# A change to a kernel

A Trainium2 kernel in raw Bass. Each change is traced through the code before it is run; then its result is given, and at the end why.

## The inputs

From the reference program:

~~~python
kernel_name = 'mk_adaln_d1_jaxref_r8_71baa8'
_drawn_inputs = setup_inputs
def setup_inputs(seed: int=0):
    np.random.seed(seed)
    _w = jnp.asarray
    def _L0_attn_setup():
        import jax, jax.numpy as jnp
        import numpy as np
        HIDDEN = 256
        KEY = 256
        EPS = 1e-05
        key = jax.random.key(seed)
        k1, k2, k3 = jax.random.split(key, 3)
        B, S = (4, 256)
        x = jax.random.normal(k1, (B, S, HIDDEN), dtype=jnp.float32)
        bq = 1.0 / np.sqrt(HIDDEN)
        qkv = jax.random.uniform(k2, (HIDDEN, KEY * 3), minval=-bq, maxval=bq, dtype=jnp.float32)
        bo = 1.0 / np.sqrt(KEY)
        o_proj = jax.random.uniform(k3, (KEY, HIDDEN), minval=-bo, maxval=bo, dtype=jnp.float32)
        gamma = jnp.ones((HIDDEN,), dtype=jnp.float32)
        beta = jnp.zeros((HIDDEN,), dtype=jnp.float32)
        return {'x': x, 'qkv': qkv, 'o_proj': o_proj, 'gamma': gamma, 'beta': beta}
    _L0_attn_in = _L0_attn_setup()
    def _L0_ffn_setup():
        import jax, jax.numpy as jnp
        import numpy as np
        TOP_K = 4
        key = jax.random.key(seed)
        ks = jax.random.split(key, 8)
        B, S, D, E, H, HS = (2, 256, 256, 16, 128, 512)
        scaled = lambda k, shape, fan: jax.random.normal(k, shape, jnp.float32) * fan ** (-0.5)
        return {'x': jax.random.normal(ks[0], (B, S, D), jnp.float32), 'w_router': scaled(ks[1], (D, E), D), 'we1': scaled(ks[2], (E, D, H), D), 'we3': scaled(ks[3], (E, D, H), D), 'we2': scaled(ks[4], (E, H, D), H), 'ws1': scaled(ks[5], (D, HS), D), 'ws3': scaled(ks[6], (D, HS), D), 'ws2': scaled(ks[7], (HS, D), HS)}
    _L0_ffn_in = _L0_ffn_setup()
    _L0_c = _w((lambda *s: np.random.randn(*s).astype(np.float32) * 0.05)(2, 256))
    _L0_wmod = _w((lambda *s: np.random.randn(*s).astype(np.float32) * 0.05)(256, 6 * 256) * 256 ** (-0.5))
    _d = {'L0_attn_x': _L0_attn_in['x'], 'L0_attn_qkv': _L0_attn_in['qkv'], 'L0_attn_o_proj': _L0_attn_in['o_proj'], 'L0_attn_gamma': _L0_attn_in['gamma'], 'L0_attn_beta': _L0_attn_in['beta'], 'L0_ffn_w_router': _L0_ffn_in['w_router'], 'L0_ffn_we1': _L0_ffn_in['we1'], 'L0_ffn_we3': _L0_ffn_in['we3'], 'L0_ffn_we2': _L0_ffn_in['we2'], 'L0_ffn_ws1': _L0_ffn_in['ws1'], 'L0_ffn_ws3': _L0_ffn_in['ws3'], 'L0_ffn_ws2': _L0_ffn_in['ws2'], 'L0_c': _L0_c, 'L0_wmod': _L0_wmod}
    _x0 = _d['L0_attn_x']
    _d['L0_attn_x'] = jax.random.normal(jax.random.fold_in(jax.random.key(seed), 1), (2, 1024, 256), dtype=_x0.dtype)
    del _x0
    return _d
def setup_inputs(seed=0):
    import zlib
    import numpy as np
    out = dict(_drawn_inputs(seed))
    spreads = {'L0_attn_gamma': (1.0, 0.6), 'L0_attn_beta': (0.0, 0.8)}
    factors = {'L0_attn_qkv': 5.127,
     'L0_attn_o_proj': 5.288,
     'L0_ffn_w_router': 3.585,
     'L0_ffn_we1': 3.366,
     'L0_ffn_we3': 3.273,
     'L0_ffn_we2': 3.227,
     'L0_ffn_ws1': 7.321,
     'L0_ffn_ws3': 6.899,
     'L0_ffn_ws2': 6.845}
    for name, (base, spread) in spreads.items():
        noise = np.random.default_rng([zlib.crc32(name.encode()), seed]).standard_normal(out[name].shape)
        drawn = base * np.exp(spread * noise) if base else spread * noise
        out[name] = jnp.asarray(drawn.astype(out[name].dtype))
    for name, factor in factors.items():
        out[name] = (out[name] * factor).astype(out[name].dtype)
    return out
~~~

## The kernel

This version passes the check below. Parts that the changes do not touch are left out, as marked.

~~~python
from contextlib import ExitStack
import concourse.bass as bass
from concourse import mybir
F32 = mybir.dt.float32
F32R = mybir.dt.float32r
I32 = mybir.dt.int32
U32 = mybir.dt.uint32
ALU = mybir.AluOpType
ACT = mybir.ActivationFunctionType
AX = mybir.AxisListType
PE_ENGINE, SP_ENGINE, DVE_ENGINE = mybir.EngineType.PE, mybir.EngineType.SP, mybir.EngineType.DVE
P = 128
D = 256
DC = D // P
B, S = 2, 1024
T = B * S
NT = S // P
TILES = B * NT
# ... lines 19 to 22 left out
SH = HS // H
EX = SH + E
TB = 512
NB = T // TB
BT = TB // P
# ... lines 28 to 39 left out
ORDER = (0, 1, 2, 3, 4, 5, 8, 6, 9, 7, 10, 11, 12, 13, 14, 15)
AT = tuple(ORDER.index(tile) for tile in range(TILES))
# ... lines 42 to 52 left out
NPAIR = NTL // 2
UNITS_SH = NB * SH
RING = 4
Y_ROWS = T * (TOPK + 1) + 2 * RING * P
LOADS = ((7, 12), (0, 4), (4, 7), (12, 16))
LOAD_OF = {e: n for n, (first, end) in enumerate(LOADS) for e in range(first, end)}
def tiles_of(n):
    return range(1 if n == NPAIR - 1 else 2)
def loads_of(n):
    return sum(len(tiles_of(m)) for m in range(n % RING, n + 1, RING))
def products(n):
    return sum(1 + len(tiles_of(m)) for m in range(n + 1))
OWN = 6
RINGED = NPAIR - OWN
def own_loads():
    return sum(len(tiles_of(n)) for n in range(RINGED, NPAIR))
OWN_BEHIND = {5 + 3 * m: RINGED + m for m in range(OWN)}
# ... lines 70 to 75 stand in the diff
def end_of_place(k, b):
    if k < TOPK - 1 or GROUP_OF[b] == NG - 1:
        return k
    return TOPK + GROUP_OF[b]
ADDED_AHEAD = {NPAIR - 3: NB - 1, NPAIR - 2: 0, NPAIR - 1: 1}
def slot_of(tile):
    if tile < NT:
        return tile
    return tile if tile < NT + BT else tile - NT - BT
UNITS_OF = [index // BT + 1 for index in (index_of(t) for t in range(TILES))]
UNITS = sum(UNITS_OF)
def units_of(t):
    first, i = sum(UNITS_OF[:t]), index_of(t)
# ... lines 89 to 92 left out
def token_runs():
    runs = []
    for t, tile in enumerate(ORDER):
# ... lines 96 to 114 left out
for _group in (g for s in range(FIRST, LAST + 2) for g in norms_of(s)):
    _count = len(set(POWERS.values())) + 1
# ... lines 117 to 120 left out
UNITS_FIRST = 12
QUERY_FIRST = {1: 3, 2: 3, 3: 1}
def adaln_block(nc, x, qkv, o_proj, gamma, beta, w_router, we1, we3, we2, ws1, ws3, ws2, c_in, wmod, out):
# ... lines 124 to 126 left out
    with ctx:
# ... lines 128 to 133 left out
        def at(name, where, shape, dt=F32):
            return nc.alloc_sbuf_tensor_at(name, list(shape), dt, offset=ORIGIN + 4 * where)
# ... lines 136 to 159 left out
        rows_c = at("rows_c", SCR + 512, [B * DC, P])
        rows_gb = at("rows_gb", SCR + 640, [2 * DC, P])
        mask_raw = at("mask_raw", SCR + 1280, [P, P])
        RP = A + 12800
        rpool = at("rpool", RP, [P, Bq + 17408 - RP], F32R)
        w_hi_r = at("w_hi_routed", Bq + 3072, [P, E, WX], F32R)
        act_g = at("act_g", Bq + 15360, [P, 2, TB])
        act_t = at("act_t", Bq + 15360, [P, TAIL, TB])
        act_kept = at("act_kept", C + 2048, [P, TB])
        gated = at("gated", Bq + 16384, [P, BT, D])
        def unit(n):
            if n < UNITS_FIRST:
                return 2 * (n % 2), act_g[:, n % 2, :]
            if n == UNITS_FIRST:
                return 0, act_kept[:]
            m = (n - UNITS_FIRST) % TAIL
            return (0, 2, 6)[m], act_t[:, m, :]
        def before_unit(n):
            if n < UNITS_FIRST:
                return n - 2
            return max(n - TAIL, UNITS_FIRST - 1)
        h2T_hi = at("h2T_hi", C, [P, NB, DC, TB], F32R)
        h2T_lo = at("h2T_lo", C + 4096, [P, NB, DC, TB], F32R)
        xT_hi = at("xT_hi", C, [P, 2, 2, DC, P], F32R)
        gT_hi = at("gT_hi", C + 1024, [P, 2, 2, P], F32R)
        r_silu = at("r_silu", C + 1536, [P, 2, 2, H])
        xT_lo = at("xT_lo", C + 4096, [P, 2, 2, DC, P], F32R)
        gT_lo = at("gT_lo", C + 5120, [P, 2, 2, P], F32R)
        r_g = at("r_g", C + 5632, [P, 2, 2, H])
        x1 = at("x1", X1, [P, TILES, D])
        hrow = at("hrow", HR, [P, TILES, ROW])
        hrow_i = hrow[:].bitcast(I32)
        empty = at("empty", HR + (TILES - 1) * ROW, [P, ROW])
        xs = at("xs", HR, [P, RING, 2, ROW])
        xs_own = [at(f"xs_own{n}", where, [P, ROW]) for n, where in enumerate(
# ... lines 195 to 198 left out
        y_in = [at(f"y_in{k}", where, [P, TILES, D]) for k, where in enumerate(
# ... lines 200 to 202 left out
        ident = sb("ident", [P, P])
# ... lines 204 to 255 left out
        def r_part(at_, n):
            return rpool[:, at_:at_ + n]
# ... lines 258 to 272 left out
        def vq(v0, q0, t):
            at = v_at(v0, ORDER[t])
            apart = q0 + t % 2 * D - at
            return r_part(at, 2 * apart).rearrange("p (two x) -> p two x", two=2)[:, :, 0:D]
# ... lines 277 to 283 left out
        ps = ctx.enter_context(nc.psum_tensor("ps", [P, 8, BANK], F32))
# ... lines 285 to 292 left out
        def pv_side(t, at_, n):
            bank = Y1 if t == TILES - 1 else 2 * (t % 2) + 1
            return ps[:, bank, at_:at_ + n]
# ... lines 296 to 300 left out
        s_out = sem("out_stored")
# ... lines 302 to 312 left out
        tl = {n: sem("t_" + n) for n in (
            "bn1", "stat1", "u", "h", "bn2", "stat2", "xlo", "negmax", "vqlo", "ptlo", "rinv", "x1", "bn3", "stat3",
# ... lines 315 to 333 left out
        s_ab, s_y, s_silu, s_g, s_gated, s_shared = (sem(n) for n in (
# ... lines 335 to 338 left out
        s_rxT, s_rxhi, s_rxlo, s_rgu, s_rsilu, s_rg, s_rgT, s_rghi, s_rglo, s_rdown, s_ry = (sem("r_" + n) for n in (
            "xT", "xhi", "xlo", "gate_up", "silu", "g", "gT", "ghi", "glo", "down", "y"))
        s_yin = [[sem(f"y_in{k}_{b}") for b in range(NB)] for k in (1, 2, 3)]
        s_mark_const, s_marks = sem("mark_const"), sem("marks")
        s_sum, s_scaled, s_done = sem("sums"), sem("rows_scaled"), sem("tiles_done")
        x_t = x.rearrange("b (i p) d -> b i p d", p=P)
        out_t = out.rearrange("b (i p) d -> (b i) p d", p=P)
        def load_routed(eng, first, end, sem_):
            for c in range(DC):
                rows = slice(c * P, (c + 1) * P)
                for w, to in ((we1, w1_at(c)), (we3, w3_at(c))):
                    eng.dma_start(w_raw_r[:, first:end, to:to + H],
# ... lines 351 to 365 left out
        def whole(b):
            return [m[:, b * BT:(b + 1) * BT, :] for m in y_in]
        block = ctx.enter_context(nc.Block())
        @block.sync
        def _(sp):
# ... lines 371 to 398 left out
            for c in range(DC):
                rows = slice(c * P, (c + 1) * P)
# ... lines 401 to 413 left out
            for n, (first, end) in enumerate(LOADS):
# ... lines 415 to 431 left out
            def load_rows(n, of, loaded):
                for i in tiles_of(n):
                    row = sp.snap(of[i], min_val=0, max_val=XG_ROWS - P)
                    sp.dma_start(rows_of(n)[i], xg[bass.ds(row, P), :]).then_inc(loaded, 16)
            for n in range(RINGED):
# ... lines 437 to 445 left out
                if n in OWN_BEHIND:
                    m = OWN_BEHIND[n]
                    sp.load(own_place, places[0:1, 2 * m:2 * m + 2])
                    if m == RINGED:
                        sp.wait_ge(s_y, UNITS_FIRST)
                        sp.wait_ge(s_shared, UNITS_FIRST // SH)
                    load_rows(m, own_place, s_own)
            for k in range(TOPK):
                for b in (3, 0, 1, 2) if k < TOPK - 1 else range(NB):
                    if b == 3 or k == TOPK - 1:
                        for r in range(RING):
                            sp.wait_ge(s_back[r], counts[end_of_place(k, b), r])
                    first = (1 + k) * T + b * TB
                    sp.dma_start(whole(b)[k], yb[first:first + TB, :].rearrange("(p t) d -> p t d", t=BT)
                                 ).then_inc(s_yin[max(k, 1) - 1][b], 16)
            for b in range(NB - 1):
# ... lines 462 to 474 stand in the diff
            nc.gpsimd.memset(ident[:], 1.0).then_inc(s_const, 1)
            nc.gpsimd.memset(mask_raw[:], 0.0).then_inc(s_const, 1)
            nc.gpsimd.memset(minus_half[:], -0.5).then_inc(s_const, 1)
            pool.wait_ge(s_const, 3)
            pool.wait_ge(s_eps, 1)
            nc.gpsimd.affine_select(out=ident[:], in_=ident[:], compare_op=ALU.is_equal, fill=0.0, base=0,
                                    pattern=[[-1, P]], channel_multiplier=1).then_inc(s_const, 1)
            nc.gpsimd.affine_select(out=mask_raw[:], in_=mask_raw[:], compare_op=ALU.is_ge, fill=MASKED,
                                    base=0, pattern=[[-1, P]], channel_multiplier=1).then_inc(s_const, 1)
            nc.gpsimd.memset(empty[:], 0.0).then_inc(s_empty, 1)
            def router_constants():
                nc.gpsimd.memset(ones[:], 1.0).then_inc(s_ones2, 1)
                nc.gpsimd.memset(earlier[:], 1.0).then_inc(s_ones2, 1)
# ... lines 488 to 506 left out
            def inverse_std(group):
                (n, t), count = group[0], POWERS[group[0]]
                norms, j = slice(n - 1, group[-1][0]), place_of(n, t)
# ... lines 510 to 513 left out
                nc.gpsimd.tensor_tensor(v, mv[:, norms, j, 1], eps[:].broadcast_to(wide), ALU.add).then_inc(s_veps, 1)
# ... lines 515 to 518 left out
            def mean_shift(n, t):
                j = place_of(n, t)
                inverted(pool, n, t)
                nc.gpsimd.tensor_scalar(shift[:, n - 1, t % 4:t % 4 + 1], mv[:, n - 1, j, 0:1],
                                        rstd[:, n - 1, j:j + 1], -1.0, ALU.mult, ALU.mult
                                        ).then_inc(tl[f"shift{n}"], 1)
            def residual(t):
# ... lines 526 to 528 left out
                mine = x1[:, ORDER[t], :]
                nc.gpsimd.tensor_tensor(mine, h[:, t % 2, :], mod_a[:, row_of(t), 2 * D:3 * D], ALU.mult
                                        ).then_inc(tl["rmul"], 1)
                done(pool, "rmul", t)
                nc.gpsimd.tensor_tensor(mine, mine, x_in[:, t % 4, :], ALU.add
# ... lines 534 to 547 left out
            for s in range(FIRST, LAST + 2):
                if -3 < s < 0:
                    residual(s + 3)
                for m, group in enumerate(norms_of(s)):
# ... lines 552 to 582 left out
        def _(act):
# ... lines 584 to 603 left out
            nc.scalar.activation(ident_r[:], ident[:], ACT.Copy).then_inc(s_constr, 1)
# ... lines 605 to 639 left out
            def silu_step(n):
# ... lines 641 to 644 left out
                elif n != UNITS_FIRST:
                    act.wait_ge(s_y, before_unit(n) + 1)
                if n == UNITS_FIRST + 1:
                    act.wait_ge(s_shared, UNITS_FIRST // SH)
# ... lines 649 to 652 left out
            def norm2(t):
# ... lines 654 to 657 left out
                nc.scalar.activation(hrow[:, t, 0:D], x1[:, ORDER[t], :], ACT.Identity, scale=rstd[:, 2, j:j + 1],
# ... lines 659 to 683 left out
            for s in range(FIRST, LAST + 1):
# ... lines 685 to 736 left out
                if 0 <= t < TILES:
# ... lines 738 to 747 left out
                    else:
                        nc.scalar.activation(vq(V_HI, Q_HI, t), ps[:, Y1, :].rearrange("p (two x) -> p two x", two=2),
# ... lines 750 to 759 left out
                if s - 1 in RANKED_AT and s < LAST:
                    router_exp(RANKED_AT.index(s - 1))
# ... lines 762 to 773 left out
            for n in range(2, UNITS_FIRST):
# ... lines 775 to 805 left out
            silu_step(UNITS_FIRST)
# ... lines 807 to 818 left out
            for n in range(UNITS_FIRST + 1, UNITS_SH):
                silu_step(n)
        @block.vector
        def _(dve):
# ... lines 823 to 826 left out
            def modulation1(b):
                dve.wait_ge(s_mod1_mm, b + 1)
                nc.vector.tensor_copy(mod_a[:, b, 0:D], ps[:, b, 0:D]).then_inc(s_mod1, 1)
                nc.vector.tensor_scalar(mod_a[:, b, D:2 * D], ps[:, b, D:2 * D], 1.0, None, ALU.add
                                        ).then_inc(s_mod1, 1)
            gates = [0]
            def gate(dst, src, tmp):
# ... lines 834 to 836 left out
                then(nc.vector.tensor_scalar(tmp, src, 0.0, 2.0, ALU.is_ge, ALU.mult))
                if src is not dst:
                    then(nc.vector.tensor_scalar(dst, src, -1.0, GATE_FLOOR, ALU.mult, ALU.max))
# ... lines 840 to 842 left out
                else:
                    dve.wait_ge(s_gt, gates[0])
                    then(nc.vector.scalar_tensor_tensor(out=dst, in0=dst, scalar=-1.0, in1=dst, op0=ALU.mult,
# ... lines 846 to 849 left out
                return nc.vector.scalar_tensor_tensor(out=dst, in0=tmp, scalar=-1.0, in1=dst, op0=ALU.add,
                                                      op1=ALU.mult)
# ... lines 852 to 860 left out
            def wvo_gate(b):
                dve.wait_ge(s_wvo_raw, 1)
                dve.wait_ge(s_ga, b + 1)
                for c in range(DC):
                    last = nc.vector.tensor_tensor(wT_sb[:, b, c, :], wT_sb[:, 2, c, :], mod_a[:, b, 2 * D:3 * D],
                                                   ALU.mult)
# ... lines 867 to 871 left out
            def modulation2():
                dve.wait_ge(s_cols_mm, 1)
                for half in range(2):
                    for c in range(DC):
                        src = ps[:, 4, (half * DC + c) * B:(half * DC + c + 1) * B]
                        last = nc.vector.tensor_scalar(mod_cols[:, :, half, c], src, float(half), None, ALU.add)
# ... lines 878 to 895 left out
            def vq_lo(t):
# ... lines 897 to 905 left out
                nc.vector.tensor_tensor(vq(V_LO, Q_LO, t), ps[:, Y1, :].rearrange("p (two x) -> p two x", two=2),
                                        vq(V_HI, Q_HI, t).bitcast(F32), ALU.subtract).then_inc(tl["vqlo"], 1)
            def norm2_lo(t):
                b, j = divmod(ORDER[t], BT)
                done(dve, "hhi", t)
                tok = slice(j * P, (j + 1) * P)
# ... lines 912 to 930 left out
            def route_choose(g):
                mine = lg[:, g % 2]
# ... lines 933 to 935 left out
                for t in range(BT):
                    link(nc.vector.max(top8[:, t, :], mine[:, t, :]))
                settle()
                nc.vector.tensor_tensor(cw[:], mine, top8[:, :, 0:1].broadcast_to(full), ALU.subtract
                                        ).then_inc(s_shifted, 1)
                fourth = top8[:, :, TOPK - 1:TOPK].broadcast_to(full)
                link(nc.vector.tensor_tensor(above[:], mine, fourth, ALU.is_gt))
                link(nc.vector.tensor_tensor(chosen[:], mine, fourth, ALU.is_equal))
                settle()
                link(nc.vector.tensor_reduce(need[:], above[:], AX.X, ALU.add))
                link(nc.vector.tensor_tensor_scan(flat(nth), flat(reset_e), flat(chosen), 0.0, ALU.mult, ALU.add))
                settle()
                link(nc.vector.tensor_scalar(need[:], need[:], -1.0, float(TOPK), ALU.mult, ALU.add))
# ... lines 949 to 951 left out
                link(nc.vector.tensor_tensor(chosen[:], chosen[:], nth[:], ALU.mult))
                settle()
                nc.vector.tensor_tensor(chosen[:], chosen[:], above[:], ALU.add).then_inc(s_chosen, 1)
            def route_count(g):
                dve.wait_ge(s_chosen, g + 1)
                link(nc.vector.tensor_tensor_scan(flat(nth), flat(reset_e), flat(chosen), 0.0, ALU.mult, ALU.add))
                link(nc.vector.tensor_reduce(in_group[:], chosen[:].rearrange("p t e -> p e t"), AX.X, ALU.add))
                settle()
                link(nc.vector.tensor_tensor(picked[:], nth[:], chosen[:], ALU.mult))
                nc.vector.tensor_tensor(carry[:, g + 1, :], carry[:, g, :], in_group[:, :, 0], ALU.add
                                        ).then_inc(s_carry, 1)
                dve.wait_ge(s_carry, g + 1)
            def rank_read(g):
# ... lines 965 to 968 left out
                nc.vector.tensor_tensor(above[:], src.rearrange("p (t e) -> p t e", e=E),
                                        region[:].rearrange("p (t e) -> p t e", t=1).broadcast_to(full), ALU.add
                                        ).then_inc(s_rank_read, 1)
            def route_slots(g):
                tiles = slice(g * BT, (g + 1) * BT)
                def end_of(m, i):
                    return m[:, tiles, D:ROW].rearrange("p t (e two) -> p t e two", two=2)[:, :, :, i]
                link(nc.vector.scalar_tensor_tensor(
                    out=end_of(hrow_i, 0), in0=nth[:], scalar=float(T),
                    in1=tok_at[:, tiles].rearrange("p (t e) -> p t e", e=1).broadcast_to(full),
                    op0=ALU.mult, op1=ALU.add))
                dve.wait_ge(s_rexp, g + 1)
                link(nc.vector.tensor_tensor(cw[:], cw[:], chosen[:], ALU.mult))
                settle()
                link(nc.vector.tensor_reduce(total[:], cw[:], AX.X, ALU.add))
                dve.wait_ge(s_rank_read, g + 1)
                for k in range(TOPK):
                    link(nc.vector.scalar_tensor_tensor(out=matched[:, k, :], in0=flat(picked), scalar=float(k + 1),
                                                        in1=flat(above), op0=ALU.is_equal, op1=ALU.mult))
# ... lines 988 to 990 left out
                link(nc.vector.scalar_tensor_tensor(out=end_of(hrow, 1), in0=cw[:], scalar=TOPK / (TOPK + 1.0),
                                                    in1=total[:].broadcast_to(full), op0=ALU.mult, op1=ALU.mult))
                settle()
                with nc.allow_low_precision(reason="whole numbers, one of each sum is not nought"):
                    nc.vector.tensor_reduce(slot_u[:, tiles, :].rearrange("p t k -> p k t"),
                                            matched[:].rearrange("p k (t e) -> p k t e", e=E), AX.X, ALU.add
                                            ).then_inc(s_slots, 1)
            def route_places():
# ... lines 999 to 1007 left out
                link(nc.vector.tensor_reduce(tiles_of.rearrange("p (e m) -> p e m", m=1), over[:], AX.X, ALU.add))
# ... lines 1009 to 1011 left out
                link(nc.vector.tensor_tensor_scan(upto, ones[:, 0:E], tiles_of, 0.0, ALU.mult, ALU.add))
# ... lines 1013 to 1018 left out
                link(nc.vector.tensor_reduce(tv[:, 0:1], past, AX.X, ALU.add))
                settle()
                link(nc.vector.tensor_tensor(a1, own, from_, ALU.mult))
                link(nc.vector.tensor_tensor(a2, own, count, ALU.mult))
                settle()
                link(nc.vector.tensor_reduce(tv[:, 1:2], a1, AX.X, ALU.add))
                link(nc.vector.tensor_reduce(tv[:, 2:3], a2, AX.X, ALU.add))
                settle()
                link(nc.vector.tensor_scalar(tv[:, 3:4], lane[:], tv[:, 1:2], float(P), ALU.subtract, ALU.mult))
# ... lines 1028 to 1031 left out
                link(nc.vector.tensor_scalar(tv[:, 7:8], tv[:, 6:7], 2.0, float(D), ALU.mult, ALU.add))
# ... lines 1033 to 1035 left out
                link(nc.vector.scalar_tensor_tensor(out=tv[:, 5:6], in0=tv[:, 0:1], scalar=float(CAP), in1=tv[:, 4:5],
                                                    op0=ALU.mult, op1=ALU.add))
                nc.vector.tensor_tensor(tv[:, 8:9], tv[:, 3:4], tv[:, 4:5], ALU.subtract).then_inc(s_tv, 1)
            def route_marks():
# ... lines 1040 to 1046 left out
                link(nc.vector.tensor_reduce(last_tile[:, TOPK:ENDS, :], begun_of, AX.X, ALU.add))
                settle()
                link(nc.vector.tensor_scalar(last_tile[:, TOPK:ENDS, 0], last_tile[:, TOPK:ENDS, 0],
                                             tb[:, 3, E - 1:E], None, ALU.add))
                settle()
                dve.wait_ge(s_mark_const, 1 + RING)
                for first, end in ((0, TOPK), (TOPK, ENDS)):
# ... lines 1054 to 1059 left out
                    link(nc.vector.tensor_reduce(passed[:, first:end, :],
                                                 begun.rearrange("p (k r n) -> p k r n", k=n, r=RING), AX.X, ALU.add))
                    settle()
                nc.vector.scalar_tensor_tensor(out=marks[:], in0=passed[:], scalar=32.0,
                                               in1=sent_all[:].broadcast_to((P, ENDS, RING)),
                                               op0=ALU.mult, op1=ALU.min).then_inc(s_marks, 1)
            def route_tables():
# ... lines 1067 to 1076 left out
                link(nc.vector.tensor_tensor(aside[:, 0, :], aside[:, 0, :], spare[:], ALU.mult))
# ... lines 1078 to 1086 left out
            def g_step(n):
                bank, whole = unit(n)
                dve.wait_ge(s_silu, n + 1)
                nc.vector.scalar_tensor_tensor(out=whole, in0=whole, scalar=1.0 / (TOPK + 1), in1=ps[:, bank + 1, :],
                                               op0=ALU.mult, op1=ALU.mult).then_inc(s_g, 1)
            def shared_out(b):
                dve.wait_ge(s_y, SH * (b + 1))
# ... lines 1094 to 1098 left out
                for i in range(2):
                    nc.vector.tensor_tensor(gated[:, i * BT // 2:(i + 1) * BT // 2, :],
                                            ps[:, 4 + i, :].rearrange("p (t d) -> p t d", d=D), gate_, ALU.mult
                                            ).then_inc(s_gated, 1)
                dve.wait_ge(s_gated, 2 * (b + 1))
                mine = x1[:, b * BT:(b + 1) * BT, :]
                done(dve, "z2", max(AT[b * BT:(b + 1) * BT]))
                nc.vector.tensor_tensor(mine, mine, gated[:], ALU.add).then_inc(s_shared, 1)
            sums = [0]
            def then(ins):
                sums[0] += 1
                ins.then_inc(s_sum, 1)
            def summed():
                dve.wait_ge(s_sum, sums[0])
            def add_place(b, k):
                y = whole(b)
                dve.wait_ge(s_yin[k - 1][b], 32 if k == 1 else 16)
                if k > 1:
                    summed()
                then(nc.vector.tensor_tensor(y[0], y[0], y[k], ALU.add))
            def gate_of(b, n):
                return gate_b[:, b * TB // S:b * TB // S + 1, :].broadcast_to((P, n, D))
            def scale(b):
                y = whole(b)[0]
                summed()
                nc.vector.tensor_tensor(y, y, gate_of(b, BT), ALU.mult).then_inc(s_scaled, 1)
            def finish(b):
                mine = x1[:, b * BT:(b + 1) * BT, :]
# ... lines 1127 to 1142 stand in the diff
                nc.vector.tensor_tensor(x1[:, ORDER[t], :], h[:, t % 2, :], mod_a[:, row_of(t), 2 * D:3 * D], ALU.mult
                                        ).then_inc(tl["rmul"], 1)
            def residual_added(t):
                done(dve, "rmul", t)
                nc.vector.tensor_tensor(x1[:, ORDER[t], :], x1[:, ORDER[t], :], x_in[:, t % 4, :], ALU.add
                                        ).then_inc(tl["resid"], 1)
            def stats1(a):
                dve.wait_ge(s_x[a % 4], (a // 4 + 1) * 16)
                stats(1, x_in[:, a % 4, :], a)
            def norm1_centred(c):
                done(dve, "stat1", c)
                done(dve, "resid", c - 2)
                done(dve, "xn", c - 2)
                if index_of(c) == 0:
                    dve.wait_ge(s_mod1, 2 * (row_of(c) + 1))
                nc.vector.scalar_tensor_tensor(out=h[:, c % 2, :], in0=x_in[:, c % 4, :],
                                               scalar=mv[:, 0, c % 4, 0:1], in1=mod_a[:, row_of(c), D:2 * D],
                                               op0=ALU.subtract, op1=ALU.mult).then_inc(tl["u"], 1)
            def norm1_scaled(c):
                inverted(dve, 1, c)
                done(dve, "u", c)
                nc.vector.scalar_tensor_tensor(out=h[:, c % 2, :], in0=h[:, c % 2, :],
                                               scalar=rstd[:, 0, c % 4:c % 4 + 1], in1=mod_a[:, row_of(c), 0:D],
                                               op0=ALU.mult, op1=ALU.add).then_inc(tl["h"], 1)
# ... lines 1167 to 1204 left out
            for s in range(0, LAST + 1):
# ... lines 1206 to 1232 left out
                if 0 <= t < TILES:
                    done(dve, "exp", t)
                    done(dve, "x1", t - 4)
# ... lines 1236 to 1242 left out
                if 0 <= t < TILES:
                    if t in RANKED_AT:
                        rank_read(RANKED_AT.index(t))
# ... lines 1246 to 1250 left out
                    nc.vector.scalar_tensor_tensor(out=x1[:, ORDER[t], :], in0=pv_out(t),
                                                   scalar=rinv[:, t % 4:t % 4 + 1], in1=x1[:, ORDER[t], :],
                                                   op0=ALU.mult, op1=ALU.add).then_inc(tl["x1"], 1)
# ... lines 1254 to 1257 left out
                if 0 <= t < TILES:
                    done(dve, "x1", t)
                    stats(3, x1[:, ORDER[t], :], t)
# ... lines 1261 to 1276 left out
                if s in RANKED_AT:
                    route_choose(RANKED_AT.index(s))
                if s in RANKED_AT:
                    route_count(RANKED_AT.index(s))
                if s - 1 in RANKED_AT:
                    route_slots(RANKED_AT.index(s - 1))
# ... lines 1283 to 1298 left out
            for n in range(SH, UNITS_FIRST):
# ... lines 1300 to 1334 left out
            def g_rows(n):
                dve.wait_ge(s_rsilu, n + 1)
                dve.wait_ge(s_kept, kept(n))
                of = slice(2 * n, 2 * n + len(tiles_of(n)))
                nc.vector.tensor_tensor(dest[:, of], ends[:, n, 0:len(tiles_of(n)), 0].bitcast(I32),
                                        aside[:, 0, of], ALU.max).then_inc(s_rg, 1)
                for i in tiles_of(n):
                    nc.vector.scalar_tensor_tensor(out=r_g[:, n % 2, i, :], in0=r_silu[:, n % 2, i, :],
                                                   scalar=ends[:, n, i, 1:2],
                                                   in1=ps[:, n % 2, i * D + H:(i + 1) * D], op0=ALU.mult,
                                                   op1=ALU.mult).then_inc(s_rg, 1)
            g_step(UNITS_FIRST)
            x_lo_rows(0)
            shared_out(UNITS_FIRST // SH - 1)
            for n in range(NPAIR + 1):
                if n in ADDED_AHEAD:
                    add_place(ADDED_AHEAD[n], 1)
                if n < NPAIR:
                    g_rows(n)
                if n == 0:
                    x_lo_rows(1)
                if n + 2 < NPAIR:
# ... lines 1357 to 1366 stand in the diff
            finish(0)
            add_place(1, 3)
            g_step(UNITS_FIRST + 2)
            scale(1)
            finish(1)
            add_place(2, 3)
# ... lines 1373 to 1382 stand in the diff
                nc.tensor.matmul(dst, w[0], x_[0], start=first, stop=False)
                nc.tensor.matmul(dst, w[0], x_[1], start=False, stop=False)
                return nc.tensor.matmul(dst, w[1], x_[0], start=False, stop=last)
            def modulation(dst, n0, n1, b):
                for c in range(DC):
                    last = nc.tensor.matmul(dst, silu_c[:, b, c:c + 1].broadcast_to((P, P)), wmod_sb[:, c, n0:n1],
                                            start=(c == 0), stop=(c == DC - 1))
                return last
            def turning(count):
                for _ in range(count):
                    nc.tensor.matmul(ps[:, X0, 0:P], eps[:].broadcast_to((P, P)), eps[:].broadcast_to((P, P)),
                                     start=True, stop=True)
            def rows_turned(rows, at_):
                nc.tensor.transpose(ps[:, 3, D + at_:D + at_ + 4], rows[:], ident[0:4, 0:4]).then_inc(s_turned, 1)
# ... lines 1397 to 1406 left out
            for m, bank in ((0, 6), (1, 7), (2, 5)):
                for k in range(DC):
                    for c in range(DC):
                        last = nc.tensor.transpose(ps[:, bank, k * D + c * P:k * D + (c + 1) * P],
                                                   qkv_sb[:, c, m * D + k * P:m * D + (k + 1) * P], ident[:])
# ... lines 1412 to 1434 left out
            def modulation2():
                pe.wait_ge(s_ld_wmod[2], 16)
                for half in range(2):
                    for m in range(DC):
                        n0 = (3 + half) * D + m * P
                        for c in range(DC):
                            last = nc.tensor.matmul(ps[:, 4, (half * DC + m) * B:(half * DC + m + 1) * B],
# ... lines 1442 to 1446 left out
            def transpose_back(t):
# ... lines 1448 to 1452 left out
                if t < TILES:
                    for c in range(DC):
                        last = nc.tensor.transpose(ps[:, Y0, c * P:(c + 1) * P], hrow[:, t, c * P:(c + 1) * P],
                                                   ident[:])
                if t > 0:
                    for c in range(DC):
                        last = nc.tensor.transpose(ps[:, Y0, D + c * P:D + (c + 1) * P], h2f[:, (t - 1) % 2, c, :],
                                                   ident[:])
                last.then_inc(tl["h2T"], 1)
            def logits(t, to):
# ... lines 1463 to 1465 left out
                for c in range(DC):
                    last = nc.tensor.matmul(to, h2f[:, t % 2, c, :], wr[:, c, :], start=(c == 0), stop=(c == DC - 1))
                return last
            def rank(g, to):
# ... lines 1470 to 1473 left out
                by_tile = to.rearrange("p (t e) -> p t e", e=E)
                nc.tensor.matmul(to, earlier[:], chosen[:].rearrange("p t e -> p (t e)"), start=True, stop=False)
# ... lines 1476 to 1480 left out
                                 start=False, stop=True).then_inc(s_rank_mm, 1)
            def tile_places():
                pe.wait_ge(s_carry, NG)
                nc.tensor.matmul(ps[:, Y1, COUNT_AT:COUNT_AT + E], ones[:], carry[:, NG, :], start=True, stop=True)
                nc.tensor.matmul(ps[:, Y1, COUNT_AT + E:COUNT_AT + E + NG - 1], ones[:],
                                 carry[:, 1:NG, E - 1:E].rearrange("p g e -> p (g e)"), start=True, stop=True)
            def tile_values():
                pe.wait_ge(s_tv, 1)
                for n, what in enumerate((5, 7, 6, 8, 2)):
                    last = nc.tensor.matmul(ps[:, Y0, n * NTL:(n + 1) * NTL], tv[:, what:what + 1].broadcast_to((P, P)),
                                            ident[:, 0:NTL], start=True, stop=True)
                last.then_inc(s_places_mm, 1)
            def gate_up(n):
                b, e = divmod(n, SH)
                pe.wait_ge(s_wlo_s, min(e, n) + 1)
                if n >= 2:
                    pe.wait_ge(s_g, before_unit(n) + 1)
                elif n == 1:
                    done(pe, "exp", TILES - 1)
                first = unit(n)[0]
                for bank, to in ((first, w1_at), (first + 1, w3_at)):
                    if n == 0 and to is w3_at:
                        done(pe, "x1", TILES - 2)
                    for c in range(DC):
                        cols_ = slice(to(c), to(c) + H)
                        last = split3(ps[:, bank, :], (w_hi_s[:, e, cols_], w_lo_s[:, e, cols_]),
                                      (h2T_hi[:, b, c, :], h2T_lo[:, b, c, :]), c == 0, c == DC - 1)
                last.then_inc(s_ab, 1)
            def down(n, tiles=range(BT)):
                b, e = divmod(n, SH)
                pe.wait_ge(s_g, n + 1)
                for j in tiles:
                    if e == 0 and 0 < b < NB - 1 and j % 2 == 0:
                        pe.wait_ge(s_gated, 2 * (b - 1) + j // 2 + 1)
                    to = ps[:, 4 + j // 2, j % 2 * D:(j % 2 + 1) * D]
                    tok = slice(j * P, (j + 1) * P)
                    last = nc.tensor.matmul(to, unit(n)[1][:, tok], w_raw_s[:, e, W2:WX],
                                            start=(e == 0 and b < NB - 1 and j % 2 == 0), stop=(e == SH - 1),
                                            skip_group_check=True)
                if BT - 1 in tiles or n == UNITS_SH - 1:
# ... lines 1521 to 1527 stand in the diff
                    nc.tensor.matmul(ps[:, 4 + j // 2, j % 2 * D:(j % 2 + 1) * D], ident[:],
                                     y_in[k][:, (NB - 1) * BT + j, :], start=(first and j % 2 == 0), stop=False,
                                     skip_group_check=True)
            for s in range(FIRST, LAST + 1):
                if s == -1:
                    modulation1()
                    gate_a()
                if s == 0:
                    gate_b(0)
                    gate_b(1)
                t = s - 1
                if 0 <= t < TILES:
                    if t == 0:
                        pe.wait_ge(s_cols, 1)
                    if t == 1:
                        pe.wait_ge(s_gb_raw, 1)
                    done(pe, "exp", t)
                    for u, first, n in units_of(t):
                        done(pe, "ptlo", u - 2)
                        for j in range(n):
                            last = nc.tensor.transpose(ps[:, X0 + u % 2, j * P:(j + 1) * P],
                                                       probs[:, t % 2, (first + j) * P:(first + j + 1) * P], ident[:])
                        last.then_inc(tl["pT"], 1)
                t = s
                if 0 <= t < TILES:
# ... lines 1553 to 1563 left out
                    for first in range(0, i + 1, BT):
# ... lines 1565 to 1567 left out
                        if first > 0:
                            done(pe, "x1", t - 2)
                        four, keys = slot_of(row0 + first) // BT, slice(0, (end - first) * P)
# ... lines 1571 to 1579 left out
                if 0 <= t < TILES:
# ... lines 1581 to 1586 left out
                    for c in range(DC):
                        last = nc.tensor.transpose(ps[:, Y0, c * P:(c + 1) * P], xn[:, t % 2, c * P:(c + 1) * P],
                                                   ident[:])
# ... lines 1590 to 1593 left out
                if 0 <= t < TILES:
                    done(pe, "xf", t)
                    done(pe, "vqlo", t - 1)
                    mine = [keys_of(m, t) for m in (xnT_hi, xnT_lo)]
                    def values(bank):
                        done(pe, "xlo", t)
                        if index_of(t) == 0:
                            pe.wait_ge(s_wvo_lo, row_of(t) + 1)
                        for c in range(DC):
                            last = split3(ps[:, bank, 0:D], [m[:, c, :] for m in mine],
                                          (wvo_hi[:, row_of(t), c, :], wvo_lo[:, row_of(t), c, :]), c == 0, c == DC - 1)
                        return last
# ... lines 1606 to 1612 left out
                    if t in QUERY_FIRST:
# ... lines 1614 to 1616 left out
                        done(pe, "x1", t - 3)
                        values(QUERY_FIRST[t]).then_inc(tl["vq"], 1)
                    else:
                        queries()
                        values(Y1).then_inc(tl["vq"], 1)
# ... lines 1622 to 1625 left out
                if 0 <= t < TILES:
                    done(pe, "x1", t - 2)
# ... lines 1628 to 1631 left out
                    if t in RANKED_AT:
                        rank(RANKED_AT.index(t), pv_side(t, RANK_AT, BT * E))
# ... lines 1634 to 1650 left out
            def last_logits(t):
                done(pe, "x1", TILES - 1)
# ... lines 1653 to 1657 left out
            def load_experts(first, end, to):
                pe.load(expert[2 * to:2 * (to + end - first)], places[0:1, 2 * NTL + 2 * first:2 * NTL + 2 * end])
            transpose_back(TILES - 2)
            down(0)
            last_logits(TILES - 3)
            for n in range(2, UNITS_FIRST):
                gate_up(n)
                if n == 2:
                    last_logits(TILES - 2)
                    transpose_back(TILES - 1)
                    down(1)
# ... lines 1669 to 1678 left out
                if n == UNITS_FIRST - HELD // 8:
                    pe.wait_ge(s_places, 3)
                if n >= UNITS_FIRST - HELD // 8:
                    first = 8 * (n - UNITS_FIRST) + HELD
                    load_experts(first, first + 8, first)
                if n >= 4:
                    down(n - 2)
            down(UNITS_FIRST - 2)
            gate_up(UNITS_FIRST)
# ... lines 1688 to 1691 left out
            def rows_back(n):
# ... lines 1693 to 1695 left out
                for i in tiles_of(n):
                    for c in range(DC):
                        last = nc.tensor.transpose(ps[:, 6 + n % 2, (i * DC + c) * P:(i * DC + c + 1) * P],
                                                   rows_of(n)[i][:, c * P:(c + 1) * P], ident[:])
                last.then_inc(s_rxT, 1)
            def rows_gate_up(n, of):
                pe.wait_ge(s_rxlo, n + 1)
                if n < 2:
                    pe.wait_ge(s_g, UNITS_FIRST + 1)
# ... lines 1705 to 1707 left out
                for i in tiles_of(n):
                    for c in range(DC):
                        last = split3(ps[:, n % 2, i * D:(i + 1) * D],
                                      (xT_hi[:, n % 2, i, c, :], xT_lo[:, n % 2, i, c, :]),
                                      (row(w_hi_r, of[i], c * D, (c + 1) * D), row(w_lo_r, of[i], c * D, (c + 1) * D)),
                                      c == 0, c == DC - 1)
                last.then_inc(s_rgu, 1)
            def g_back(n):
                pe.wait_ge(s_rg, products(n))
                if n < 2:
                    pe.wait_ge(s_g, UNITS_FIRST)
                for i in tiles_of(n):
                    last = nc.tensor.transpose(ps[:, 2 + n % 2, i * P:(i + 1) * P], r_g[:, n % 2, i, :], ident[:])
                last.then_inc(s_rgT, 1)
            def rows_down(n, of):
# ... lines 1723 to 1725 left out
                else:
                    pe.wait_ge(s_gated, 2 * (UNITS_FIRST // SH))
                for i in tiles_of(n):
                    last = split3(ps[:, 4 + n % 2, i * D:(i + 1) * D], (gT_hi[:, n % 2, i, :], gT_lo[:, n % 2, i, :]),
                                  (row(w_hi_r, of[i], W2, WX), row(w_lo_r, of[i], W2, WX)), True, True)
                last.then_inc(s_rdown, 1)
            down(UNITS_FIRST - 1, range(0, BT // 2))
            rows_back(0)
            down(UNITS_FIRST - 1, range(BT // 2, BT))
            rows_back(1)
            of = {}
            for n in range(NPAIR + 2):
                done_pairs = n - 2
                if done_pairs > 0 and done_pairs % 8 == 0 and HELD + done_pairs <= NPAIR:
                    load_experts(HELD + done_pairs - 8, HELD + done_pairs, done_pairs - 8)
                if n < NPAIR:
                    of[n] = experts_of(n)
                    rows_gate_up(n, of[n])
                if n + 2 < NPAIR:
                    rows_back(n + 2)
                if 0 <= n - 1 < NPAIR:
                    g_back(n - 1)
                if 0 <= n - 2:
                    rows_down(n - 2, of[n - 2])
# ... lines 1750 to 1764 stand in the diff
def kernel(**inputs):
    import numpy as _np
    import concourse.bacc as _bacc
    from concourse import mybir as _mybir
    from concourse.bass_utils import run_bass_kernel_spmd as _run
    nc = _bacc.Bacc("TRN2", target_bir_lowering=False, num_devices=1)
    arrays, args = {}, []
    for name in _INS:
        a = _np.ascontiguousarray(inputs[name])
        arrays[f"in_{name}_dram"] = a
        args.append(nc.dram_tensor(f"in_{name}_dram", a.shape, _mybir.dt.from_np(a.dtype), kind="ExternalInput").ap())
    for i, (shape, dtype) in enumerate(_OUTS):
        dt = _mybir.dt.from_np(_np.dtype(dtype))
# ... lines 1778 to 1781 left out
~~~

## The check

Each version is built for the chip and then run in the instruction-level simulator with its race detector on. The run must end, and the outputs must be finite and agree with the reference within bounds. A version can fail by a data race, a semaphore race, a deadlock, NaN or inf, wrong values, a read of memory that it has not written, or a refusal by the build. The simulator fills memory that was never written with NaN and refuses most reads of bytes that still belong to an earlier tile.

## Change 1, to the kernel above

~~~diff
--- before.py
+++ after.py
@@ -70,6 +70,7 @@
 def kept(n):
     return sum(len(tiles_of(m)) for m in range(n + 1))
 TAIL = 3
+LAST_PIECES = (range(0, 2), range(2, 3), range(3, 4))
 NG = TILES // BT
 GROUP_OF = [max(AT[b * BT:(b + 1) * BT]) // BT for b in range(NB)]
 ENDS = TOPK + NG - 1
@@ -462,13 +463,13 @@
                 sp.wait_ge(s_done, b + 1)
                 for t in range(b * BT, (b + 1) * BT):
                     sp.dma_start(out_t[t], x1[:, t, :]).then_inc(s_out, 16)
-            for i in range(2):
-                sp.wait_ge(s_done, NB + i)
-                two = slice((2 * NB - 2 + i) * BT // 2, (2 * NB - 1 + i) * BT // 2)
-                sp.dma_start(out_t[two].rearrange("t p d -> p t d"), x1[:, two, :]).then_inc(s_out, 16)
+            for n, piece in enumerate(LAST_PIECES):
+                sp.wait_ge(s_done, NB + n)
+                of = slice((NB - 1) * BT + piece[0], (NB - 1) * BT + piece[-1] + 1)
+                sp.dma_start(out_t[of].rearrange("t p d -> p t d"), x1[:, of, :]).then_inc(s_out, 16)
             for r in range(RING):
                 sp.wait_ge(s_back[r], 16 * loads_of(NPAIR - RING + r))
-            sp.wait_ge(s_out, 16 * (TILES - 2))
+            sp.wait_ge(s_out, 16 * (TILES - BT + len(LAST_PIECES)))
         @block.gpsimd
         def _(pool):
             nc.gpsimd.memset(eps[:], EPS).then_inc(s_eps, 1)
@@ -1127,16 +1128,18 @@
                 dve.wait_ge(s_shared, b + 1)
                 dve.wait_ge(s_scaled, b + 1)
                 nc.vector.tensor_tensor(mine, mine, whole(b)[0], ALU.add).then_inc(s_done, 1)
-            def last_shared(i):
-                dve.wait_ge(s_y, UNITS_SH - 1 + 2 * i)
-                nc.vector.tensor_tensor(gated[:, (1 - i) * BT // 2:(2 - i) * BT // 2, :],
-                                        ps[:, 4 + i, :].rearrange("p (t d) -> p t d", d=D), gate_of(NB - 1, BT // 2),
-                                        ALU.mult).then_inc(s_gated, 1)
-            def last_rows(i):
-                j = 2 * NB - 2 + i
-                mine = x1[:, j * BT // 2:(j + 1) * BT // 2, :]
-                dve.wait_ge(s_gated, 2 * (NB - 1) + i + 1)
-                nc.vector.tensor_tensor(mine, mine, gated[:, (1 - i) * BT // 2:(2 - i) * BT // 2, :], ALU.add
+            def last_shared(n, piece):
+                first, m = piece[0], len(piece)
+                dve.wait_ge(s_y, UNITS_SH - 1 + n + (BT - 1 in piece))
+                at_ = first % 2 * D
+                nc.vector.tensor_tensor(gated[:, first:first + m, :],
+                                        ps[:, 4 + first // 2, at_:at_ + m * D].rearrange("p (t d) -> p t d", d=D),
+                                        gate_of(NB - 1, m), ALU.mult).then_inc(s_gated, 1)
+            def last_rows(n, piece):
+                first = (NB - 1) * BT + piece[0]
+                mine = x1[:, first:first + len(piece), :]
+                dve.wait_ge(s_gated, 2 * (NB - 1) + n + 1)
+                nc.vector.tensor_tensor(mine, mine, gated[:, piece[0]:piece[0] + len(piece), :], ALU.add
                                         ).then_inc(s_done, 1)
             def residual_scaled(t):
                 done(dve, "resid", t - 1)
@@ -1357,10 +1360,11 @@
                     x_lo_rows(n + 2)
                 if 0 <= n - 1:
                     g_rows_lo(n - 1)
+            add_place(NB - 1, 2)
             add_place(2, 1)
             add_place(0, 2)
+            add_place(1, 2)
             g_step(UNITS_FIRST + 1)
-            add_place(1, 2)
             add_place(2, 2)
             add_place(0, 3)
             scale(0)
@@ -1373,10 +1377,9 @@
             g_step(UNITS_FIRST + 3)
             scale(2)
             finish(2)
-            last_shared(0)
-            last_rows(0)
-            last_shared(1)
-            last_rows(1)
+            for n, piece in enumerate(LAST_PIECES):
+                last_shared(n, piece)
+                last_rows(n, piece)
         @block.tensor
         def _(pe):
             def split3(dst, w, x_, first, last):
@@ -1521,7 +1524,7 @@
                     last.then_inc(s_y, 1)
             def place_sum(k, first):
                 if k == 0:
-                    pe.wait_ge(s_sum, list(ADDED_AHEAD.values()).index(NB - 1) + 1)
+                    pe.wait_ge(s_sum, len(ADDED_AHEAD) + 1)
                 else:
                     pe.wait_ge(s_yin[k - 1][NB - 1], 16)
                 for j in range(BT):
@@ -1750,15 +1753,14 @@
             gate_up(UNITS_FIRST + 1)
             pe.wait_ge(s_ry, NPAIR)
             place_sum(0, True)
-            place_sum(2, False)
             down(UNITS_FIRST)
             gate_up(UNITS_FIRST + 2)
             down(UNITS_FIRST + 1)
             gate_up(UNITS_FIRST + 3)
             place_sum(3, False)
-            for half in (range(0, BT // 2), range(BT // 2, BT)):
-                down(UNITS_FIRST + 2, half)
-                down(UNITS_FIRST + 3, half)
+            for piece in LAST_PIECES:
+                down(UNITS_FIRST + 2, piece)
+                down(UNITS_FIRST + 3, piece)
 _INS = ['L0_attn_x', 'L0_attn_qkv', 'L0_attn_o_proj', 'L0_attn_gamma', 'L0_attn_beta', 'L0_ffn_w_router',
         'L0_ffn_we1', 'L0_ffn_we3', 'L0_ffn_we2', 'L0_ffn_ws1', 'L0_ffn_ws3', 'L0_ffn_ws2', 'L0_c', 'L0_wmod']
 _OUTS = [((B, S, D), 'float32')]
~~~

### Trace

1. The diff, hunk by hunk.
- `LAST_PIECES` = tiles (0,1), (2), (3) of block 3.
- Sync: three output stores in place of two; final `s_out` wait 16·(16−4+3)=240.
- Vector: `last_shared`/`last_rows` take pieces. They touch `gated`, banks 4 and 5, `s_y`, `s_gated`, `s_done`, and the order of the `gated` halves changes.
- Vector: `add_place(NB - 1, 2)` is added and `add_place(1, 2)` moves ahead of `g_step(13)`.
- Vector: the tail becomes a loop over pieces.
- Tensor: `place_sum(0)` waits `s_sum` ≥ `len(ADDED_AHEAD) + 1` = 4.
- Tensor: `place_sum(2, False)` goes, and the last `down` calls run by pieces.

2. Constants. NB=4, BT=4, UNITS_FIRST=12. UNITS_OF and `units_of` are untouched. `before_unit` and `SH` with `UNITS_FIRST // SH` = 3 blocks give SH=4 and UNITS_SH=16. Units 12..15 belong to block 3.

3. Stores. Blocks 0..2 store 4 tiles each (12), and the pieces add 3, so there are 15 increments of 16 = 240. Slices are 12:14, 14:15 and 15:16. `s_done` is 3 after `finish(2)`, then 4, 5, 6. The waits `NB + n` are 4, 5, 6. The output side agrees.

4. `s_y`. Units 0..13 raise it to 14 (unit 11 is split and increments only in its second half). Piece 0: `down(14)` does not increment and `down(15)` gives 15. Piece 1: `down(15)` gives 16. Piece 2: `down(14)` gives 17 and `down(15)` gives 18. The waits `UNITS_SH - 1 + n + (BT - 1 in piece)` are 15, 16, 18. Each equals the completion of its piece, so the counts are sound.

5. `s_gated`. Three `shared_out` calls give 6; each piece adds one. `last_rows` waits 7, 8, 9. Correct.

6. Sums. Are place 2's rows of block 3 still added? `ADDED_AHEAD` issues three adds, for blocks 3, 0 and 1. The new `add_place(NB - 1, 2)` is the fourth `then`, making `s_sum` 4. It waits `s_yin[1][3]` ≥ 16 and `summed()` before adding into y[0]. `place_sum(0, True)` waits for 4, so it reads y0+y1+y2; place 3 is still summed by PE. The total is intact, and the dropped wait on `s_yin[1][3]` moved into the DVE add.

7. Can the earlier `add_place(1, 2)` deadlock with `g_step(13)`? It needs rows that come back through `s_back`, which depend on the routed pairs. On PE all `rows_down` calls precede `gate_up(13)`, and `down(13)`, which needs `g_step(13)`, comes later still. No printed producer of those rows waits for `g_step(13)`. The ACT and scatter lines are partly left out; nothing printed makes a cycle.

8. PSUM accumulation flags. In block 3 `start` is false in `down`, since `b < NB - 1` fails. `place_sum(0, True)` starts each bank at even j. Splitting tiles 2 and 3 clears no bits.

9. PSUM slices. Piece 1: bank 4+2//2=5, `at_`=0, width 256. Piece 2: bank 5, `at_`=256, width 256. Piece 0: bank 4, width 512. Shapes agree with `gate_of(3, m)`. The DVE operand is one PSUM tensor and one SBUF tensor, which is legal.

10. Does DVE read bank 5 while PE writes it? After `down(15, range(2, 3))` raises `s_y` to 16, DVE reads bank 5 columns 0:256. PE goes straight on to `down(14, range(3, 4))`, writing bank 5 columns 256:512. Its only waits are `pe.wait_ge(s_g, n + 1)`, already met; the `s_gated` wait needs `e == 0 and 0 < b < NB - 1`, false here. Nothing orders the two. The Trainium skill's PSUM page says that a PE write and a VectorE read in one bank and quadrant collide even at disjoint columns. The old halves used bank 4 then bank 5, which kept them apart. This is a bank conflict.

11. The `gated` bytes. `gated` is at Bq+16384, [BT, D] = 1024 words: 16384..17408. `act_t` is at Bq+15360, three units of 512 words: 15360..16896. So `act_t[:, 2, :]` occupies 16384..16896, exactly `gated[:, 0:2, :]`. Which unit lives there? `m = (n - 12) % 3`: unit 13 → 1, unit 14 → 2, unit 15 → 0. Unit 14 is in `gated[:, 0:2]`.

12. Old order: `last_shared(0)` wrote `gated[:, (1 - i) * BT // 2:...]` with i=0, which is 2:4 (16896..17408), clear of `act_t`. Only `last_shared(1)`, after `s_y` ≥ 17, wrote 0:2, when both units' `down` calls were finished.

13. New order: `last_shared(0, range(0,2))` waits `s_y` ≥ 15 and writes `gated[:, 0:2, :]`, i.e. all 512 columns of unit 14. Who still reads them? `down(14, range(2, 3))` takes `unit(14)[1][:, 256:384]` as its stationary operand, and `down(14, range(3, 4))` takes 384:512. Both come after the increment to 15 on PE and wait only on `s_g` ≥ 15, already met. DVE slot 1 of `gated` is words 256..511 of that unit: exactly those columns. No semaphore orders the write after the reads.

14. Could the reads be ordered by some hidden wait? A DVE wait for later PE work would need `s_y` ≥ 17, and the printed wait is 15. The write/read pair is therefore unordered. `down(14)` for tile 3 is likely to read products already overwritten, so wrong values would also follow.

15. Later pieces: piece 1 writes `gated[:, 2:3]` and piece 2 writes 3:4, beyond 16896, so neither touches `act_t`. Their `x1` rows 14 and 15 are separate.

16. Weighing. Counts, sums and stores hold. Two unordered pairs remain: DVE overwriting unit 14's activations in `gated[:, 0:2]` against PE's `down(14)` of tiles 2 and 3, and the bank 5 read against PE's write for tile 3. The SBUF one arises first, as soon as `s_y` reaches 15. Wrong values are its consequence. The forecast is a reported data race.

Verdict before the run: it fails with a data race (chance of passing: 3 in 100).

### Result

The version failed with a data race.

~~~text
RaceCondition: Single-core race (core 0)
WRITE(gated_73) without proper synchronization with prior op READ(act_t_71) which is PE instruction #2020, but this WRITE is only synchronized with PE instructions through #2019.
Prior Instruction I-9925 :  PE Matmult wait:S[g]>=15 out=[dt.float32@ps_set+2560:[[4096, 128], [1, 256]]] in=[dt.float32@w_raw_shared_49_set+2048:[[3072, 128], [1, 256]], dt.float32@act_t_71_set+1280:[[1536, 128], [1, 128]]] start_tensor_calc=False stop_tensor_calc=False tile_size=(128, 128) tile_position=(0, 0) 
Current Instruction I-5228 : DVE TensorTensor wait:S[down_mm]>=15 out=[dt.float32@gated_73_set:[[1024, 128], [1, 512]]] in=[dt.float32@ps_set+2048:[[4096, 128], [1, 512]], dt.float32@gate_b_104_set+256:[[512, 128], [0, 2], [1, 256]]] op=AluOpType.mult  update:S[shared_gated]++1
~~~

## Trying a fix

Steps 11 and 13 found it: PE #2020 (`S[g]>=15`, `act_t_71+1280`) is piece 1's `down(14)`, overwritten by `last_shared(0)` at `S[down_mm]>=15`. Rotating the `gated` slots by two restores disjointness or finished reads. Step 10's bank 5 pair additionally needs PE to await `s_gated`.

~~~diff
--- before.py
+++ after.py
@@ -1131,7 +1131,8 @@
             def last_shared(n, piece):
                 first, m = piece[0], len(piece)
+                to = (first + BT // 2) % BT
                 dve.wait_ge(s_y, UNITS_SH - 1 + n + (BT - 1 in piece))
                 at_ = first % 2 * D
-                nc.vector.tensor_tensor(gated[:, first:first + m, :],
+                nc.vector.tensor_tensor(gated[:, to:to + m, :],
                                         ps[:, 4 + first // 2, at_:at_ + m * D].rearrange("p (t d) -> p t d", d=D),
                                         gate_of(NB - 1, m), ALU.mult).then_inc(s_gated, 1)
@@ -1140,5 +1141,6 @@
                 mine = x1[:, first:first + len(piece), :]
                 dve.wait_ge(s_gated, 2 * (NB - 1) + n + 1)
-                nc.vector.tensor_tensor(mine, mine, gated[:, piece[0]:piece[0] + len(piece), :], ALU.add
+                to = (piece[0] + BT // 2) % BT
+                nc.vector.tensor_tensor(mine, mine, gated[:, to:to + len(piece), :], ALU.add
                                         ).then_inc(s_done, 1)
             def residual_scaled(t):
@@ -1759,5 +1761,7 @@
             gate_up(UNITS_FIRST + 3)
             place_sum(3, False)
-            for piece in LAST_PIECES:
+            for n, piece in enumerate(LAST_PIECES):
+                if piece[0] % 2:
+                    pe.wait_ge(s_gated, 2 * (NB - 1) + n)
                 down(UNITS_FIRST + 2, piece)
                 down(UNITS_FIRST + 3, piece)
~~~

Piece 0 uses slots 2:4, clear of `act_t`. Piece 1 uses slot 0, whose unit 14 columns were last read before `s_y` 15; piece 2 uses slot 1 after 18. PE waits for `s_gated` 8 before tile 3, after signalling 16, which is all that the DVE product of tile 2 needs, so no cycle arises. The third increment follows `s_y` 18. The remaining risk is a hidden fault in the moved additions, whose surrounding lines are partly left out. Chance of passing: 90 in 100.

The patched version passed the check.

The run confirms that the patched version passes, though it was not run on a chip. The rotated slots cure the SBUF race and keep all three pieces. The added `s_gated` wait gives up the overlap of tile 3's matmuls with the DVE product of tile 2. No message had named the bank 5 conflict and no run tested that wait alone, so its need rests on the bank rule.

## Why change 1 failed

The rule is that a write into overlaid bytes needs either bytes that no pending matmul reads, or an ordering after the last such matmul, for example a wait for a count that only that matmul or a later PE matmul completes. A count raised by an earlier PE instruction covers nothing that PE issues after it. Before the change `gated` slots 2:4 were written first, outside `act_t`, and slots 0:2 only at `s_y` of 17.

The same overlap is unordered on a chip, so wrong products are possible there (not run).

The trace in hindsight. Steps 11 and 13 decided the SBUF race and hold. Recounting gives `s_y` 15, 16, 17, 18; `s_gated` 7, 8, 9; `s_sum` 4; stores 240. Step 7 rested on left-out ACT and scatter lines; the pass of the patched version agrees with it. The failing result settles the SBUF overlap only; step 10's bank conflict follows from the printed lines and the bank rule, and the patched version orders that pair by a semaphore.

To carry over. When a final stage is cut into finer pieces, recompute for each piece which bytes of an overlaid buffer it writes and which later matmuls still read them. Check also whether two pieces now share a PSUM bank while one is read and the other written.
